# A change to a kernel

A Trainium2 kernel in raw Bass. Each change is traced through the code before it is run; then its result is given, and at the end why.

## The inputs

From the reference program:

~~~python
kernel_name = 'mk_decoder_postln_d1_seqx_r4_5f543e'
~~~

The reference program's inputs, by name, type and shape:

~~~text
x: float32 [4, 512, 512]
ctx_2048: float32 [4, 512, 512]
L0_attn_Wq: float32 [512, 512]
L0_attn_Wk: float32 [512, 512]
L0_attn_Wv: float32 [512, 512]
L0_attn_Wp: float32 [512, 512]
L0_xattn_w: float32 [512]
L0_xattn_u: float32 [512]
L0_ffn_gate_w: float32 [1408, 512]
L0_ffn_up_w: float32 [1408, 512]
L0_ffn_down_w: float32 [512, 1408]
L0_ffn_gate_s: float32 [1408]
L0_ffn_up_s: float32 [1408]
L0_ffn_down_s: float32 [512]
~~~

## The kernel

This version passes the check below. Parts that the changes do not touch are left out, as marked.

~~~python
from contextlib import ExitStack
from math import log, sqrt
import concourse.bass as bass
from concourse import mybir
F32 = mybir.dt.float32
F16 = mybir.dt.float16
ACT = mybir.ActivationFunctionType
ALU = mybir.AluOpType
AX = mybir.AxisListType
P = 128
B, T, C = 4, 512, 512
H, HD = 16, 32
INTER = 1408
NT = T // P
NC = C // P
NI = INTER // P
PAIRS = H // 2
UNITS = NT * H
T_LAG, V_LAG = 3, 5
QMAX = 127.0
EPS = 1e-5
ROUND = 1.5 * 2.0 ** 23
ROUND16 = 1024.0
KV_RANGE = 32.0
Y_RANGE = 256.0
X_RANGE = 1024.0
Q, K, V = 0, 1, 2
PROJECT_STEPS = 12
def due(value):
    return not isinstance(value, int) or value > 0
def decoder_layer(nc, x, ctxT, wT, decay, bonus, gateT, upT, downT, gate_s, up_s, down_s, out):
    with ExitStack() as stack:
        def sb(name, shape, dt=F32):
            return stack.enter_context(nc.sbuf_tensor(name, shape, dt))
        def sem(name):
            return stack.enter_context(nc.semaphore(name))
# ... lines 37 to 43 left out
        arena = sb("arena", [P, 12, C])
# ... lines 45 to 67 left out
        dec = sb("dec", [P, NC])
        bon = sb("bon", [P, NC])
        exp_dec = sb("exp_dec", [P, NC])
        bon_past = sb("bon_past", [P, NC])
        bon_now = sb("bon_now", [P, NC])
# ... lines 73 to 117 left out
        e_past, e_now, ev_past, ev_now, scan_p, scan_q = (arena[:, 2 * i:2 * i + 2, :] for i in range(6))
        vT = sb("vT", [P, NC, T])
# ... lines 120 to 126 left out
        banks = [stack.enter_context(nc.psum_tensor(f"bank{i}", [P, C], F32)) for i in range(2)]
        score_bank = stack.enter_context(nc.psum_tensor("score_bank", [P, 4, C], F32))
        turn_bank = stack.enter_context(nc.psum_tensor("turn_bank", [P, 2, C], F32))
        turn16 = turn_bank[:, :, :].bitcast(F16)
        FG, FU = banks
# ... lines 132 to 134 left out
        small_loaded = sem("small_loaded")
# ... lines 136 to 143 left out
        decay_exp = sem("decay_exp")
# ... lines 145 to 187 left out
        x1_ready = sem("x1_ready")
        x1T_done = sem("x1T_done")
        e_past_ready = sem("e_past_ready")
        e_now_ready = sem("e_now_ready")
        ev_past_ready = sem("ev_past_ready")
        ev_now_ready = sem("ev_now_ready")
        wkv_chunk_ready = sem("wkv_chunk_ready")
        wkvT_done = sem("wkvT_done")
        x2_ready = sem("x2_ready")
        x2_high_ready = sem("x2_high_ready")
        x2_pair_ready = sem("x2_pair_ready")
        x2T_done = sem("x2T_done")
        x2T_copied = sem("x2T_copied")
# ... lines 201 to 220 left out
        NW = 4
        def staged(m):
            return stage[:, m % 3, :].rearrange("p (k c) -> p k c", c=C)
        SLICES_A = NT + 2
        def project_banks(t):
            if isinstance(t, int) and t == NT - 1:
                return turn_bank[:, 0, :], turn_bank[:, 1, :]
            return FG[:], FU[:]
        def apart(engine, passed):
            engine.sem_inc(passed, 1)
        block = stack.enter_context(nc.Block())
        @block.sync
        def _(sp):
            sp.dma_start(x_in[:], xd[:, 0:NT, :]).then_inc(x_loaded, 16)
            for m in range(NW):
                if m >= 3:
                    sp.wait_ge(weight_ternary, m - 2)
                    sp.dma_start(dec[:], decay).then_inc(small_loaded, 16)
                    sp.dma_start(bon[:], bonus).then_inc(small_loaded, 16)
                    sp.dma_start(gs[:], gate_s).then_inc(small_loaded, 16)
                    sp.dma_start(us[:], up_s).then_inc(small_loaded, 16)
                    sp.dma_start(ds[:], down_s.partition_broadcast(P)).then_inc(small_loaded, 16)
                sp.dma_start(staged(m), wd[:, m, :, :]).then_inc(w_loaded[m], 16)
            sp.dma_start(vT[:], cd[:, 0:NC, :]).then_inc(ctx_loaded, 16)
            def store(b, t):
                sp.wait_ge(out_ready, b * NT + t + 1)
                sp.dma_start(od[:, bass.ds(b * NT + t, 1), :], o_tile[:, t % 2, :]).then_inc(out_stored[t % 2], 16)
            with sp.Fori(1, B) as b:
                if due(b * NT):
                    sp.wait_ge(x1_ready, b * NT)
                sp.dma_start(x_in[:], xd[:, bass.ds(b * NT, NT), :]).then_inc(x_loaded, 16)
                if due(b * NT):
                    sp.wait_ge(wkvT_done, b * NT)
                sp.dma_start(vT[:], cd[:, bass.ds(b * NC, NC), :]).then_inc(ctx_loaded, 16)
                for t in range(NT):
                    store(b - 1, t)
            for t in range(NT):
                store(B - 1, t)
            for stored in out_stored:
                sp.wait_ge(stored, 16 * B * NT // 2)
        @block.gpsimd
        def _(pool):
# ... lines 263 to 275 left out
            def reduce_gu():
                pool.wait_ge(gu_ready, 1)
                g.partition_all_reduce(gu_all[:], gu_max[:], P, bass.bass_isa.ReduceOp.max).then_inc(gu_all_ready, 1)
# ... lines 279 to 286 left out
            def attention_inputs(b):
                pool.wait_ge(gx_ready, b + 1)
                apart(pool, pool_passed)
                g.partition_all_reduce(gx_all[:], gx[:], P, bass.bass_isa.ReduceOp.max).then_inc(gx_all_ready, 1)
                round_x(b, 0)
                round_x(b, 1)
                for step in range(NT + 2):
                    if step + 2 < NT:
                        round_x(b, step + 2)
                    if step:
                        ffn_slice(b - 1, step - 1)
                    if step < NT:
                        t = step
                        pool.wait_ge(kv_high_ready, b * NT + t + 1)
                        for w, pair in enumerate((k_pair[:, t % 2], v_pair[:, t])):
                            last = g.tensor_tensor(pair[:, :, 1, :], kv_val[:, w * C:(w + 1) * C].rearrange("p (h d) -> p h d", d=HD),
                                                   pair[:, :, 0, :], ALU.subtract)
                        last.then_inc(kv_ready, 1)
                ffn_slice(b - 1, SLICES_A - 1)
            def unit(b, i):
                k = ring(i)
                pool.wait_ge(exp_done, number(b, i) + 1)
                if due(turn_number(b, i) - 3):
                    pool.wait_ge(turned, turn_number(b, i) - 3)
                apart(pool, pool_passed)
                g.tensor_scalar(w_int[:, k % 4, :], e127[:, k % 2, :], 1.0, ROUND16, ALU.mult,
                                ALU.add).then_inc(weights_rounded, 1)
            def attention(b):
                for i in range(H):
# ... lines 316 to 330 left out
                ffn_slice(b - 1, SLICES_A + 4)
            def project(b, t, step):
                n = b * NT + t
                if step == 8:
                    pool.wait_ge(y_high_ready, n + 1)
                    g.tensor_tensor(y_pair[:, C:], y_norm, y_pair[:, 0:C], ALU.subtract).then_inc(y_pair_ready, 1)
                if step == 15:
                    pool.wait_ge(z_val_ready, n + 1)
                    x1_row = x1_rows[:, bass.ds(t, 1), :].rearrange("p a c -> p (a c)")
                    x_row = x_in[:, bass.ds(t, 1), :].rearrange("p a c -> p (a c)")
                    g.tensor_tensor(x1_row, x1_row, x_row, ALU.add).then_inc(x1_sum_ready, 1)
            def root(which, n, t):
                pool.wait_ge(var_ready[which], n + 1)
                g.tensor_tensor(rstd[which][:, t % 2, :], var_eps[which][:, t % 2, :], minus_half[:],
                                ALU.pow).then_inc(rstd_ready[which], 1)
            def weigh_values(b, c):
                n = b * NC + c
                pool.wait_ge(e_past_ready, n + 1)
                g.tensor_tensor(ev_past[:, c % 2, :], e_past[:, c % 2, :], vT[:, c, :], ALU.mult).then_inc(ev_past_ready, 1)
                pool.wait_ge(e_now_ready, n + 1)
                g.tensor_tensor(ev_now[:, c % 2, :], e_now[:, c % 2, :], vT[:, c, :], ALU.mult).then_inc(ev_now_ready, 1)
            def x2_low(b, t):
                pool.wait_ge(x2_high_ready, b * NT + t + 1)
                g.tensor_tensor(x2_pair[:, t % 2, C:], x2_rows[:, t, :], x2_pair[:, t % 2, 0:C],
                                ALU.subtract).then_inc(x2_pair_ready, 1)
            def wkv(b):
                pool.wait_ge(ctx_loaded, (b + 1) * 16)
                weigh_values(b, 0)
                weigh_values(b, 1)
                for c in range(NC):
                    add_residual(b - 1, c)
                    if c:
                        third_root(b - 1, c - 1)
                    if c + 2 < NC:
                        weigh_values(b, c + 2)
                for t in range(NT):
                    root(0, b * 2 * NT + NT + t, t)
                    if t == 0:
                        third_root(b - 1, NT - 1)
                    if t >= 1:
                        x2_low(b, t - 1)
                x2_low(b, NT - 1)
            def ffn_slice(b, k):
                if isinstance(b, int) and b < 0:
                    return
                pool.wait_ge(hidden_high_ready, b * NI + k + 1)
                g.tensor_tensor(hT[:, k, 1, :], hidden, hT[:, k, 0, :], ALU.subtract).then_inc(hidden_pair_ready, 1)
            def add_residual(b, t):
                if isinstance(b, int) and b < 0:
                    return
                pool.wait_ge(down_read, b * NT + t + 1)
                g.tensor_tensor(o_tile[:, t % 2, :], o_tile[:, t % 2, :], x2_rows[:, t, :], ALU.add).then_inc(out_summed, 1)
            def third_root(b, t):
                if isinstance(b, int) and b < 0:
                    return
                root(1, b * NT + t, t)
            pool.wait_ge(w_loaded[V], 16)
            for (src, dst), loaded in zip(ffn_weights, ffn_loaded):
                g.dma_start(dst[:], src).then_inc(loaded, 16)
# ... lines 390 to 399 left out
            for t in range(NT):
                add_residual(B - 1, t)
                third_root(B - 1, t)
        @block.scalar
        def _(act):
            a = nc.scalar
            for m in range(NW):
                act.wait_ge(w_loaded[m], 16)
                if m >= 2:
                    act.wait_ge(weight_summed, m - 1)
                a.activation(w_abs[:, m % 2, :], stage[:, m % 3, :], ACT.Abs, accum_out=w_sum[:, m:m + 1]).then_inc(weight_summed, 1)
            act.wait_ge(constants, 1)
            act.wait_ge(small_loaded, 80)
            a.activation(exp_dec[:], dec[:], ACT.Exp).then_inc(decay_exp, 1)
            def shift_x(b, t):
                n = b * NT + t
                if t == 0:
                    act.wait_ge(x_scale_ready, b + 1)
                if due(n - 1):
                    act.wait_ge(x_rounded, n - 1)
                a.activation(x_shift[:, t % 2, :], x_in[:, t, :], ACT.Identity,
                             scale=xs[:, t:t + 1], bias=round_bias[:]).then_inc(x_shifted, 1)
            def copy_xT(b, t):
                n = b * NT + t
                act.wait_ge(xT_done, n + 1)
                if due(n - 1):
                    act.wait_ge(qkv_done, n - 1)
                a.copy(xT[:, t % 2, :], turn16[:, 0, 0:NC * P]).then_inc(xT_copied, 1)
            def attention_inputs(b):
                shift_x(b, 0)
                shift_x(b, 1)
                copy_xT(b, 0)
                for step in range(NT + 2):
                    if step + 1 < NT:
                        copy_xT(b, step + 1)
                    if step + 2 < NT:
                        shift_x(b, step + 2)
                    if step >= 2:
                        t = step - 2
                        act.wait_ge(qT_done, b * NT + t + 1)
                        a.copy(qT_even[0:P // 2, :, t * P:(t + 1) * P],
                               turn16[0:P // 2, 1, :].rearrange("p (j q) -> p j q", q=P))
                        a.copy(qT_odd[P // 2:, :, t * P:(t + 1) * P],
                               turn16[P // 2:, 1, :].rearrange("p (j q) -> p j q", q=P)).then_inc(qT_copied, 1)
                    if step:
                        hidden_high(b - 1, step - 1)
                    silu_gate(b - 1, step)
                    if step < NT:
                        t = step
                        n = b * NT + t
                        act.wait_ge(scaled_done, n + 1)
                        a.activation(scaled[:, t % 2, :], scaled[:, t % 2, :], ACT.Identity,
                                     bias=round_bias[:]).then_inc(qkv_shifted, 1)
                        act.wait_ge(kv_val_ready, n + 1)
                        if due(n - 1):
                            act.wait_ge(kT_done, n - 1)
                        for w, pair in enumerate((k_pair[:, t % 2], v_pair[:, t])):
                            last = a.copy(pair[:, :, 0, :], kv_val[:, w * C:(w + 1) * C].rearrange("p (h d) -> p h d", d=HD))
                        last.then_inc(kv_high_ready, 1)
                hidden_high(b - 1, SLICES_A - 1)
            def unit(b, i):
                k = ring(i)
                at = bass.ds(unit_index(i), 1)
                act.wait_ge(bias_done, number(b, i) + 1)
                if due(number(b, i) - 1):
                    act.wait_ge(weights_rounded, number(b, i) - 1)
                a.activation(e127[:, k % 2, :], score_bank[:, k % 4, :], ACT.Exp, bias=exp_bias[:, k % 4:k % 4 + 1],
                             scale=sc[:, at], accum_out=e_sum[:, at]).then_inc(exp_done, 1)
            def copy_y(b, i):
                act.wait_ge(turned, turn_number(b, i) + 3)
                if not (isinstance(i, int) and i >= UNITS - 2):
                    act.wait_ge(turned_copied, number(b, i) + 3)
                a.copy(y_raw[:, bass.ds(unit_index(i), 1), :].rearrange("p a d -> p (a d)"),
                       turn_bank[:, ring(i) % 2, C // 2:C // 2 + HD]).then_inc(y_copied, 1)
            def attention(b):
# ... lines 475 to 489 left out
                silu_gate(b - 1, SLICES_A + 1)
                project(b, NT - 1, 7)
                hidden_high(b - 1, SLICES_A + 1)
                project(b, NT - 1, 9)
                silu_gate(b - 1, SLICES_A + 2)
                hidden_high(b - 1, SLICES_A + 2)
                project(b, NT - 1, 14)
                silu_gate(b - 1, SLICES_A + 3)
                hidden_high(b - 1, SLICES_A + 3)
                silu_gate(b - 1, SLICES_A + 4)
                hidden_high(b - 1, SLICES_A + 4)
            def project(b, t, step):
                n = b * NT + t
                turned_y, product = project_banks(t)
                if step == 6:
                    act.wait_ge(y_scaled_done, n + 1)
                    a.activation(y_scaled, y_scaled, ACT.Identity, bias=round_bias[:]).then_inc(y_shifted, 1)
                if step == 7:
                    act.wait_ge(y_norm_ready, n + 1)
                    a.copy(y_pair[:, 0:C], y_norm).then_inc(y_high_ready, 1)
                if step == 9:
                    act.wait_ge(yT_done, n + 1)
                    a.copy(yT_pair, turned_y.bitcast(F16)).then_inc(yT_copied, 1)
                if step == 14:
                    act.wait_ge(z_quant_ready, n + 1)
                    a.activation(z_shift, product, ACT.Identity, scale=z_quant[:], bias=round_bias[:]).then_inc(z_shifted, 1)
            def wkv(b):
                for c in range(NC):
                    n = b * NC + c
                    act.wait_ge(x1T_done, n + 1)
                    if due(n - 1):
                        act.wait_ge(wkv_chunk_ready, n - 1)
                    a.activation(e_past[:, c % 2, :], score_bank[:, c, :], ACT.Exp,
                                 bias=bon_past[:, c:c + 1]).then_inc(e_past_ready, 1)
                    a.activation(e_now[:, c % 2, :], score_bank[:, c, :], ACT.Exp,
                                 bias=bon_now[:, c:c + 1]).then_inc(e_now_ready, 1)
                for t in range(NT + 1):
                    if t < NT:
                        n = b * NT + t
                        act.wait_ge(x2_ready, n + 1)
                        if due(n - 1):
                            act.wait_ge(x2T_done, n - 1)
                        a.copy(x2_pair[:, t % 2, 0:C], x2_rows[:, t, :]).then_inc(x2_high_ready, 1)
                    if t:
                        act.wait_ge(x2T_done, b * NT + t)
                        a.copy(x2T[:, :, (t - 1) * P:t * P],
                               score_bank[:, t - 1, :].bitcast(F16).rearrange("p (g q) -> p g q", q=P)).then_inc(x2T_copied, 1)
            def silu_gate(b, k):
                if isinstance(b, int) and b < 0:
                    return
                act.wait_ge(gate_done, b * NI + k + 1)
                if k:
                    act.wait_ge(hidden_ready, b * NI + k)
                a.activation(silu, FG[:], ACT.Silu, scale=gs_n[:, k:k + 1]).then_inc(silu_done, 1)
            def hidden_high(b, k):
                if isinstance(b, int) and b < 0:
                    return
                act.wait_ge(hidden_ready, b * NI + k + 1)
                a.copy(hT[:, k, 0, :], hidden).then_inc(hidden_high_ready, 1)
# ... lines 549 to 560 left out
                    hidden_high(B - 1, k - 1)
            hidden_high(B - 1, NI - 1)
        @block.tensor
        def _(pe):
            te = nc.tensor
            pe.wait_ge(constants, 1)
            for m in range(NW):
                pe.wait_ge(weight_summed, m + 1)
                if m >= 2:
                    pe.wait_ge(weight_ternary, m - 1)
                te.matmul((FG, FU)[m % 2][:, m:m + 1], ones[:], w_sum[:, m:m + 1], start=True, stop=True).then_inc(weight_total, 1)
            def attention_inputs(b):
                if not isinstance(b, int):
                    if due(b * NT):
                        pe.wait_ge(x2T_copied, b * NT)
                    if due(b * NT):
                        pe.wait_ge(x2_ready, b * NT)
                turn_x(b, 0)
                for step in range(NT + 2):
                    if step + 1 < NT:
                        turn_x(b, step + 1)
                    if step < NT:
                        t = step
                        n = b * NT + t
                        pe.wait_ge(xT_copied, n + 1)
                        if due(n):
                            pe.wait_ge(scaled_done, n)
                        if t == 0:
                            pe.wait_ge(weight_ternary, 3)
                        for w in (Q, K, V):
                            for c in range(NC):
                                last = te.matmul(score_bank[:, w, :], xT[:, t % 2, c * P:(c + 1) * P], ternT[:, w, c, :],
                                                 start=(c == 0), stop=(c == NC - 1))
                        last.then_inc(qkv_done, 1)
                    if step >= 2:
                        t = step - 2
                        n = b * NT + t
                        pe.wait_ge(kv_ready, n + 1)
                        if t == 0:
                            pe.wait_ge(xT_copied, (b + 1) * NT)
                        else:
                            pe.wait_ge(kT_copied, n)
                        for j in range(PAIRS):
                            last = te.transpose(turn16[:, 0, j * P:(j + 1) * P],
                                                k_pair[:, t % 2, 2 * j:2 * j + 2].rearrange("p h s d -> p (h s d)"), ident16[:])
                        last.then_inc(kT_done, 1)
                        pe.wait_ge(q_ready, n + 1)
                        if due(n):
                            pe.wait_ge(qT_copied, n)
                        for j in range(PAIRS):
                            last = te.transpose(turn16[:, 1, j * P:(j + 1) * P], q_int[:, t % 2, j * P:(j + 1) * P], ident16[:])
                        last.then_inc(qT_done, 1)
                    ffn_slice(b - 1, step)
            def turn_x(b, t):
                n = b * NT + t
                pe.wait_ge(x_rounded, n + 1)
                if due(n):
                    pe.wait_ge(xT_copied, n)
                if t == 0 and due(b * NT):
                    pe.wait_ge(kT_copied, b * NT)
                for c in range(NC):
                    last = te.transpose(turn16[:, 0, c * P:(c + 1) * P], x_int[:, t % 2, c * P:(c + 1) * P], ident16[:])
                last.then_inc(xT_done, 1)
# ... lines 624 to 652 left out
            def attention(b):
# ... lines 654 to 670 left out
                ffn_slice(b - 1, SLICES_A + 1)
                pe.wait_ge(y_copied, (b + 1) * UNITS)
                project(b, NT - 1, 8)
                project(b, NT - 1, 9)
                turn_x1(b, 0)
                ffn_slice(b - 1, SLICES_A + 2)
                for step in range(10, 14):
                    project(b, NT - 1, step)
                turn_x1(b, 1)
                ffn_slice(b - 1, SLICES_A + 3)
                turn_x1(b, 2)
                ffn_slice(b - 1, SLICES_A + 4)
                turn_x1(b, 3)
            def project(b, t, step):
                n = b * NT + t
                turned_y, product = project_banks(t)
                if step in (8, 9):
                    half = step - 8
                    pe.wait_ge((y_high_ready, y_pair_ready)[half], n + 1)
                    for g in range(half * NC, (half + 1) * NC):
                        last = te.transpose(turned_y.bitcast(F16)[:, g * P:(g + 1) * P], y_pair[:, g * P:(g + 1) * P], ident16[:])
                    if half:
                        last.then_inc(yT_done, 1)
                if 10 <= step < 14:
                    if step == 10:
                        pe.wait_ge(yT_copied, n + 1)
                        if isinstance(b, int):
                            pe.wait_ge(weight_ternary, NW)
                    for g in (2 * (step - 10), 2 * (step - 10) + 1):
                        last = te.matmul(product, yT_pair[:, g * P:(g + 1) * P], ternT[:, 3, g % NC, :],
                                         start=(g == 0), stop=(g == 2 * NC - 1))
                    if step == 13:
                        last.then_inc(proj_done, 1)
            def turn_x1(b, t):
                pe.wait_ge(x1_ready, b * NT + t + 1)
                for c in range(NC):
                    last = te.transpose(score_bank[:, c, t * P:(t + 1) * P], x1_rows[:, t, c * P:(c + 1) * P], ident32[:])
                    if t == NT - 1:
                        last.then_inc(x1T_done, 1)
            def wkv(b):
                for c in range(NC):
                    ffn_slice(b - 1, NI + c)
                pe.wait_ge(wkv_chunk_ready, (b + 1) * NC)
                for t in range(NT):
                    n = b * NT + t
                    if t < 2:
                        pe.wait_ge(z_shifted, (b + 1) * NT)
                    else:
                        if due(n - 1):
                            pe.wait_ge(x2_ready, n - 1)
                    for c in range(NC):
                        last = te.transpose(turn_bank[:, t % 2, c * P:(c + 1) * P], vT[:, c, t * P:(t + 1) * P], ident32[:])
                    last.then_inc(wkvT_done, 1)
                for t in range(NT):
                    n = b * NT + t
                    pe.wait_ge(x2_pair_ready, n + 1)
                    pe.wait_ge(e_now_ready, (b + 1) * NC)
                    bank = score_bank[:, t, :].bitcast(F16)
                    for g in range(2 * NC):
                        last = te.transpose(bank[:, g * P:(g + 1) * P], x2_pair[:, t % 2, g * P:(g + 1) * P], ident16[:])
                    last.then_inc(x2T_done, 1)
            def ffn_slice(b, k):
                if isinstance(b, int) and b < 0:
                    return
                if k < NI:
                    n = b * NI + k
                    if k == 0:
                        pe.wait_ge(x2T_copied, (b + 1) * NT)
                        for loaded in ffn_loaded:
                            pe.wait_ge(loaded, 16)
                    for bank, weights, done, free in ((FG, gT, gate_done, silu_done), (FU, uT, up_done, hidden_ready)):
                        if k:
                            if due(n):
                                pe.wait_ge(free, n)
                        for g in range(2 * NC):
                            last = te.matmul(bank[:], weights[:, g % NC, k * P:(k + 1) * P], x2T[:, g, :],
                                             start=(g == 0), stop=(g == 2 * NC - 1))
                        last.then_inc(done, 1)
                else:
                    t = k - NI
                    if t == 0:
                        pe.wait_ge(hidden_pair_ready, (b + 1) * NI)
                        pe.wait_ge(hidden_ready, (b + 1) * NI)
                        pe.wait_ge(silu_done, (b + 1) * NI)
                    if t >= 2:
                        if due(b * NT + t - 1):
                            pe.wait_ge(down_read, b * NT + t - 1)
                    for i in range(NI):
                        for half in range(2):
                            last = te.matmul((FG, FU)[t % 2][:], hT[:, i, half, t * P:(t + 1) * P], dT[:, i, :],
                                             start=(i == 0 and half == 0), stop=(i == NI - 1 and half == 1))
                    last.then_inc(down_done, 1)
# ... lines 763 to 772 left out
        def _(dve):
            v = nc.vector
            setup = [0]
            def in_setup(instruction):
                setup[0] += 1
                instruction.then_inc(setup_step, 1)
                dve.wait_ge(setup_step, setup[0])
# ... lines 780 to 813 left out
            def attention_inputs(b):
                dve.wait_ge(x_loaded, (b + 1) * 16)
                chain.done(v.tensor_reduce(xm[:], x_in[:], AX.X, ALU.max, apply_absolute_value=True))
                chain.done(v.tensor_scalar(xm[:], xm[:], EPS, None, ALU.max))
                chain.done(v.reciprocal(xr[:], xm[:]))
                v.tensor_scalar(xs[:], xr[:], QMAX, None, ALU.mult).then_inc(x_scale_ready, 1)
                v.tensor_reduce(gx[:], xm[:], AX.X, ALU.max).then_inc(gx_ready, 1)
                if isinstance(b, int):
                    quantise_qkv_weights()
                for w in (Q, K, V):
                    last = v.tensor_scalar(fw[:, w, :], xm[:], s127[:, w:w + 1], None, ALU.mult)
                chain.done(last)
                dve.wait_ge(gx_all_ready, b + 1)
                chain.done(v.reciprocal(gx_inv[:], gx_all[:]))
                v.tensor_scalar(kv_norm[:, 0:1], kv_unit[:, K:K + 1], gx_inv[:], None, ALU.mult)
                v.tensor_scalar(kv_norm[:, 1:2], kv_unit[:, V:V + 1], gx_inv[:], None, ALU.mult)
                v.tensor_scalar(c_score[:], gx_all[:], s_score[:], None, ALU.mult)
                chain.done(v.tensor_scalar(c_value[:], gx_all[:], s_value[:], None, ALU.mult))
                for step in range(NT + 2):
                    if step:
                        ffn_slice(b - 1, step - 1)
                    if step < NT:
                        scale_qkv(b, step)
                    if step >= 2:
                        t = step - 2
                        dve.wait_ge(kT_done, b * NT + t + 1)
                        v.tensor_copy(kT[:, :, t * P:(t + 1) * P],
                                      turn16[:, 0, :].rearrange("p (j q) -> p j q", q=P)).then_inc(kT_copied, 1)
                    if step < NT:
                        quantise_qkv(b, step)
                    if isinstance(b, int) and step == NT - 1:
                        quantise_projection()
                ffn_slice(b - 1, SLICES_A - 1)
# ... lines 847 to 864 left out
            def quantise_qkv(b, t):
# ... lines 866 to 875 left out
                v.scalar_tensor_tensor(out=kv_val.rearrange("p (g d) -> p g d", d=HD),
                                       in0=r[:, C:].rearrange("p (g d) -> p g d", d=HD), scalar=-ROUND,
                                       in1=kv_step[:].unsqueeze(2).to_broadcast([P, 2 * H, HD]),
                                       op0=ALU.add, op1=ALU.mult).then_inc(kv_val_ready, 1)
            def row_max(b, i):
                k = ring(i)
                dve.wait_ge(scores_done, number(b, i) + 1)
                v.tensor_reduce(neg_max[:, k % 4:k % 4 + 1], score_bank[:, k % 4, :], AX.X, ALU.max,
                                negate=True).then_inc(max_done, 1)
            def row_bias(b, i):
                k = ring(i)
                dve.wait_ge(max_done, number(b, i) + 1)
                v.tensor_scalar(exp_bias[:, k % 4:k % 4 + 1], neg_max[:, k % 4:k % 4 + 1],
                                sc[:, bass.ds(unit_index(i), 1)], log(QMAX),
                                ALU.mult, ALU.add).then_inc(bias_done, 1)
            def unturn(b, i):
                r = ring(i) % 2
                dve.wait_ge(turned, turn_number(b, i) + 1)
                v.tensor_scalar(wT_int[:, r, :], turn16[:, r, 0:T], -ROUND16, None, ALU.add).then_inc(turned_copied, 1)
            def attention(b):
                for i in range(H):
# ... lines 897 to 918 left out
                normalise_x1(b, 0)
                ffn_slice(b - 1, SLICES_A + 1)
                normalise_x1(b, 1)
                measure_x1(b, 2)
                ffn_slice(b - 1, SLICES_A + 2)
                normalise_x1(b, 2)
                project(b, NT - 1, 14)
                ffn_slice(b - 1, SLICES_A + 3)
                project(b, NT - 1, 15)
                measure_x1(b, 3)
                normalise_x1(b, 3)
                ffn_slice(b - 1, SLICES_A + 4)
            def measure_x1(b, t):
                dve.wait_ge(x1_sum_ready, b * NT + t + 1)
                measure(0, t, x1_rows[:, t, :], EPS, 1.0)
            def normalise_x1(b, t):
                normalise(0, b * 2 * NT + t, t, x1_rows[:, t, :], x1_rows[:, t, :], x1_ready)
            def project(b, t, step):
                n = b * NT + t
                by_head = lambda a: a.rearrange("p (h d) -> p h d", d=HD)
                if step == 4:
                    dve.wait_ge(exp_done, b * UNITS + (t + 1) * H)
                    chain.done(v.reciprocal(y_scale[:], e_sum[:, bass.ds(t * H, H)]))
                    chain.done(v.tensor_scalar(y_scale[:], y_scale[:], c_value[:], None, ALU.mult))
                if step == 5:
                    dve.wait_ge(y_copied, b * UNITS + (t + 1) * H)
                    y = y_raw[:, bass.ds(t * H, H), :]
                    chain.done(v.tensor_reduce(y_max[:], y, AX.X, ALU.max, apply_absolute_value=True))
                    chain.done(v.tensor_tensor(y_real[:], y_max[:], y_scale[:], ALU.mult))
                    chain.done(v.tensor_scalar(y_real[:], y_real[:], EPS, None, ALU.max))
                    v.tensor_reduce(y_top[:], y_real[:], AX.X, ALU.max)
                    chain.done(v.reciprocal(y_inv[:], y_real[:]))
                    v.tensor_scalar(z_step[:], y_top[:], s_proj[:], None, ALU.mult)
                    v.reciprocal(y_topinv[:], y_top[:])
                    chain.done(v.scalar_tensor_tensor(out=y_quant[:], in0=y_inv[:], scalar=QMAX, in1=y_scale[:],
                                                      op0=ALU.mult, op1=ALU.mult))
                    v.tensor_tensor(by_head(y_scaled), y, y_quant[:].unsqueeze(2).to_broadcast([P, H, HD]),
                                    ALU.mult).then_inc(y_scaled_done, 1)
                    chain.done(v.tensor_scalar(y_rel[:], y_real[:], y_topinv[:], Y_RANGE, ALU.mult, ALU.mult))
                if step == 7:
                    dve.wait_ge(y_shifted, n + 1)
                    v.scalar_tensor_tensor(out=by_head(y_norm), in0=by_head(y_scaled), scalar=-ROUND,
                                           in1=y_rel[:].unsqueeze(2).to_broadcast([P, H, HD]),
                                           op0=ALU.add, op1=ALU.mult).then_inc(y_norm_ready, 1)
                if step == 14:
                    dve.wait_ge(proj_done, n + 1)
                    product = project_banks(t)[1]
                    chain.done(v.tensor_reduce(z_max[:], product, AX.X, ALU.max, apply_absolute_value=True))
                    chain.done(v.tensor_scalar(z_real[:], z_max[:], z_step[:], EPS, ALU.mult, ALU.max))
                    chain.done(v.reciprocal(z_inv[:], z_real[:]))
                    v.tensor_scalar(z_quant[:], z_inv[:], QMAX, z_step[:], ALU.mult, ALU.mult).then_inc(z_quant_ready, 1)
                    chain.done(v.tensor_scalar(z_deq[:], z_real[:], 1.0 / QMAX, None, ALU.mult))
                if step == 15:
                    dve.wait_ge(z_shifted, n + 1)
                    v.tensor_scalar(x1_rows[:, bass.ds(t, 1), :].rearrange("p a c -> p (a c)"), z_shift, -ROUND, z_deq[:],
                                    ALU.add, ALU.mult).then_inc(z_val_ready, 1)
            def measure(which, t, src, eps, factor):
                r = t % 2
                chain.done(v.bn_stats(stats[which][:, r, :], src))
# ... lines 978 to 981 left out
            def normalise(which, n, t, src, dst, signal):
                r = t % 2
                dve.wait_ge(rstd_ready[which], n + 1)
                v.tensor_scalar(dst, src, mean_var[which][:, r, 0:1], rstd[which][:, r, :], ALU.subtract,
                                ALU.mult).then_inc(signal, 1)
            def scans(b, c):
                n = b * NC + c
                r = c % 2
                a_row = exp_dec[:, c:c + 1].to_broadcast([P, T])
                dve.wait_ge(ev_past_ready, n + 1)
                v.tensor_tensor_scan(scan_q[:, r, :], a_row, e_past[:, r, :], 0.0, ALU.mult, ALU.add)
                chain.done(v.tensor_tensor_scan(scan_p[:, r, :], a_row, ev_past[:, r, :], 0.0, ALU.mult, ALU.add))
                dve.wait_ge(ev_now_ready, n + 1)
                v.tensor_tensor(scan_q[:, r, 0:T - 1], scan_q[:, r, 0:T - 1], e_now[:, r, 1:], ALU.add)
                chain.done(v.tensor_tensor(ev_now[:, r, 1:], scan_p[:, r, 0:T - 1], ev_now[:, r, 1:], ALU.add))
                chain.done(v.reciprocal(scan_q[:, r, 0:T - 1], scan_q[:, r, 0:T - 1]))
                v.tensor_tensor(vT[:, c, 1:], ev_now[:, r, 1:], scan_q[:, r, 0:T - 1], ALU.mult).then_inc(wkv_chunk_ready, 1)
            def wkv(b):
                for c in range(NC):
                    if c >= 2:
                        third_normalise(b - 1, c - 2)
                    scans(b, c)
                    scale_down(b - 1, c)
                    if c >= 1:
                        third_measure(b - 1, c - 1)
                for t in range(NT + 1):
                    if t < NT:
                        xt = x2_rows[:, t, :]
                        if t == 0 and not isinstance(b, int):
                            dve.wait_ge(out_summed, b * NT)
                        dve.wait_ge(wkvT_done, b * NT + t + 1)
                        chain.done(v.tensor_tensor(xt, x1_rows[:, t, :], turn_bank[:, t % 2, :], ALU.add))
                        measure(0, t, xt, EPS, X_RANGE ** -2)
                    if t == 0:
                        third_measure(b - 1, NT - 1)
                        third_normalise(b - 1, NT - 2)
                    else:
                        xt = x2_rows[:, t - 1, :]
                        normalise(0, b * 2 * NT + NT + t - 1, t - 1, xt, xt, x2_ready)
                    if t == 1:
                        third_normalise(b - 1, NT - 1)
            def ffn_slice(b, k):
                if isinstance(b, int) and b < 0:
                    return
                n = b * NI + k
                dve.wait_ge(up_done, n + 1)
                dve.wait_ge(silu_done, n + 1)
                if k:
                    dve.wait_ge(hidden_pair_ready, n)
                v.scalar_tensor_tensor(out=hidden, in0=FU[:], scalar=us_n[:, k:k + 1], in1=silu,
                                       op0=ALU.mult, op1=ALU.mult).then_inc(hidden_ready, 1)
            def scale_down(b, t):
                if isinstance(b, int) and b < 0:
                    return
                dve.wait_ge(down_done, b * NT + t + 1)
                if t >= 2:
                    dve.wait_ge(out_stored[t % 2], (b * (NT // 2) + t // 2) * 16)
                v.tensor_tensor(o_tile[:, t % 2, :], (FG, FU)[t % 2][:], ds[:], ALU.mult).then_inc(down_read, 1)
            def third_measure(b, t):
                if isinstance(b, int) and b < 0:
                    return
                dve.wait_ge(out_summed, b * NT + t + 1)
                measure(1, t, o_tile[:, t % 2, :], EPS * X_RANGE ** 2, 1.0)
            def third_normalise(b, t):
                if isinstance(b, int) and b < 0:
                    return
                o = o_tile[:, t % 2, :]
                normalise(1, b * NT + t, t, o, o, out_ready)
            attention_inputs(0)
            attention(0)
            ffn_scales()
            dve.wait_ge(decay_exp, 1)
            wkv(0)
            first = chain.passed()
# ... lines 1056 to 1069 left out
    def __init__(self, engine, semaphore):
        self.engine, self.semaphore, self.base, self.count = engine, semaphore, 0, 0
    def start(self, base):
        self.base, self.count = base, 0
    def passed(self):
        return self.base + self.count
    def done(self, instruction):
        self.count += 1
        instruction.then_inc(self.semaphore, 1)
        self.engine.wait_ge(self.semaphore, self.passed())
class Unit:
    def __init__(self, t, i):
        self.t, self.i = t, i
def before(i, n):
    return Unit(i.t, i.i - n) if isinstance(i, Unit) else i - n
def ring(i):
    return i.i % H if isinstance(i, Unit) else i % H
def unit_index(i):
    return i.t * H + i.i if isinstance(i, Unit) else i
def number(b, i):
    return b * UNITS + unit_index(i)
def turn_number(b, i):
    return b * (UNITS + 2) + unit_index(i)
def tile_of(i):
    return i.t + i.i // H if isinstance(i, Unit) else i // H
def kernel(**inputs):
# ... lines 1096 to 1098 left out
    def a(name):
        return np.asarray(inputs[name])
    def columns(v):
        return np.ascontiguousarray(v.reshape(-1, P).T)
# ... lines 1103 to 1116 left out
    aps = [nc.dram_tensor(n, v.shape, F32, kind="ExternalInput").ap() for n, v in arrays.items()]
    out = nc.dram_tensor("out", (B, T, C), F32, kind="ExternalOutput").ap()
# ... lines 1119 to 1121 left out
~~~

## The check

Each version is built for the chip and then run in the instruction-level simulator with its race detector on. The run must end, and the outputs must be finite and agree with the reference within bounds. A version can fail by a data race, a semaphore race, a deadlock, NaN or inf, wrong values, a read of memory that it has not written, or a refusal by the build. The simulator fills memory that was never written with NaN and refuses most reads of bytes that still belong to an earlier tile. The race detector takes semaphore waits and drains, with what follows from them, as order. Queue order serves between TensorE's matmuls and transposes, except in the row-tile case below; on another engine it does not order a compute instruction's write after an earlier compute instruction's read, whatever the distance. It also counts as data races, when nothing orders them, two engines on one PSUM bank and 32-partition quadrant, reads included; two matmuls from different row tiles of one tiling mode into one bank and quadrant; and two Pool instructions in which different Q7 cores both read or both write the same 16 partitions, the cores being counted from each operand's start partition. A wait on an engine's compute instruction covers its earlier compute instructions. Most reads of SBUF or PSUM bytes last written under another tensor's name are refused, padding included.

## Change 1, to the kernel above

~~~diff
--- before.py
+++ after.py
@@ -191,6 +191,11 @@
         e_now_ready = sem("e_now_ready")
         ev_past_ready = sem("ev_past_ready")
         ev_now_ready = sem("ev_now_ready")
+        denominator_ready = sem("denominator_ready")
+        numerator_ready = sem("numerator_ready")
+        log_ready = sem("log_ready")
+        first_reciprocal = sem("first_reciprocal")
+        reciprocal_checked = sem("reciprocal_checked")
         wkv_chunk_ready = sem("wkv_chunk_ready")
         wkvT_done = sem("wkvT_done")
         x2_ready = sem("x2_ready")
@@ -349,20 +354,31 @@
                 g.tensor_tensor(ev_past[:, c % 2, :], e_past[:, c % 2, :], vT[:, c, :], ALU.mult).then_inc(ev_past_ready, 1)
                 pool.wait_ge(e_now_ready, n + 1)
                 g.tensor_tensor(ev_now[:, c % 2, :], e_now[:, c % 2, :], vT[:, c, :], ALU.mult).then_inc(ev_now_ready, 1)
+            def check_denominators(b, c):
+                pool.wait_ge(first_reciprocal, b * NC + c + 1)
+                g.tensor_tensor(e_now[:, c % 2, 1:], scan_q[:, c % 2, 0:T - 1], e_past[:, c % 2, 1:],
+                                ALU.mult).then_inc(reciprocal_checked, 1)
             def x2_low(b, t):
                 pool.wait_ge(x2_high_ready, b * NT + t + 1)
                 g.tensor_tensor(x2_pair[:, t % 2, C:], x2_rows[:, t, :], x2_pair[:, t % 2, 0:C],
                                 ALU.subtract).then_inc(x2_pair_ready, 1)
             def wkv(b):
                 pool.wait_ge(ctx_loaded, (b + 1) * 16)
-                weigh_values(b, 0)
-                weigh_values(b, 1)
-                for c in range(NC):
-                    add_residual(b - 1, c)
+                for c in range(0, NC, 2):
+                    weigh_values(b, c)
+                    weigh_values(b, c + 1)
                     if c:
                         third_root(b - 1, c - 1)
-                    if c + 2 < NC:
-                        weigh_values(b, c + 2)
+                    add_residual(b - 1, c)
+                    check_denominators(b, c)
+                    if c:
+                        third_root(b - 1, c)
+                        add_residual(b - 1, c + 1)
+                        check_denominators(b, c + 1)
+                    else:
+                        check_denominators(b, c + 1)
+                        add_residual(b - 1, c + 1)
+                        third_root(b - 1, c)
                 for t in range(NT):
                     root(0, b * 2 * NT + NT + t, t)
                     if t == 0:
@@ -403,14 +419,14 @@
         @block.scalar
         def _(act):
             a = nc.scalar
-            for m in range(NW):
+            def sum_weight(m):
                 act.wait_ge(w_loaded[m], 16)
                 if m >= 2:
                     act.wait_ge(weight_summed, m - 1)
                 a.activation(w_abs[:, m % 2, :], stage[:, m % 3, :], ACT.Abs, accum_out=w_sum[:, m:m + 1]).then_inc(weight_summed, 1)
+            for m in (Q, K, V):
+                sum_weight(m)
             act.wait_ge(constants, 1)
-            act.wait_ge(small_loaded, 80)
-            a.activation(exp_dec[:], dec[:], ACT.Exp).then_inc(decay_exp, 1)
             def shift_x(b, t):
                 n = b * NT + t
                 if t == 0:
@@ -456,6 +472,10 @@
                         for w, pair in enumerate((k_pair[:, t % 2], v_pair[:, t])):
                             last = a.copy(pair[:, :, 0, :], kv_val[:, w * C:(w + 1) * C].rearrange("p (h d) -> p h d", d=HD))
                         last.then_inc(kv_high_ready, 1)
+                    if isinstance(b, int) and step == NT - 1:
+                        sum_weight(NW - 1)
+                        act.wait_ge(small_loaded, 80)
+                        a.activation(exp_dec[:], dec[:], ACT.Exp).then_inc(decay_exp, 1)
                 hidden_high(b - 1, SLICES_A - 1)
             def unit(b, i):
                 k = ring(i)
@@ -493,7 +513,7 @@
                 project(b, NT - 1, 9)
                 silu_gate(b - 1, SLICES_A + 2)
                 hidden_high(b - 1, SLICES_A + 2)
-                project(b, NT - 1, 14)
+                project(b, NT - 1, 13)
                 silu_gate(b - 1, SLICES_A + 3)
                 hidden_high(b - 1, SLICES_A + 3)
                 silu_gate(b - 1, SLICES_A + 4)
@@ -510,19 +530,26 @@
                 if step == 9:
                     act.wait_ge(yT_done, n + 1)
                     a.copy(yT_pair, turned_y.bitcast(F16)).then_inc(yT_copied, 1)
-                if step == 14:
+                if step == 13:
                     act.wait_ge(z_quant_ready, n + 1)
                     a.activation(z_shift, product, ACT.Identity, scale=z_quant[:], bias=round_bias[:]).then_inc(z_shifted, 1)
             def wkv(b):
-                for c in range(NC):
-                    n = b * NC + c
-                    act.wait_ge(x1T_done, n + 1)
-                    if due(n - 1):
-                        act.wait_ge(wkv_chunk_ready, n - 1)
-                    a.activation(e_past[:, c % 2, :], score_bank[:, c, :], ACT.Exp,
-                                 bias=bon_past[:, c:c + 1]).then_inc(e_past_ready, 1)
-                    a.activation(e_now[:, c % 2, :], score_bank[:, c, :], ACT.Exp,
-                                 bias=bon_now[:, c:c + 1]).then_inc(e_now_ready, 1)
+                for pair in range(0, NC, 2):
+                    for c in (pair, pair + 1):
+                        n = b * NC + c
+                        act.wait_ge(x1T_done, n + 1)
+                        if due(n - 1):
+                            act.wait_ge(wkv_chunk_ready, n - 1)
+                        a.activation(e_past[:, c % 2, :], score_bank[:, c, :], ACT.Exp,
+                                     bias=bon_past[:, c:c + 1]).then_inc(e_past_ready, 1)
+                        a.activation(e_now[:, c % 2, :], score_bank[:, c, :], ACT.Exp,
+                                     bias=bon_now[:, c:c + 1]).then_inc(e_now_ready, 1)
+                    for c in (pair, pair + 1):
+                        act.wait_ge(denominator_ready, b * NC + c + 1)
+                        a.activation(e_now[:, c % 2, 1:], scan_q[:, c % 2, 0:T - 1], ACT.Ln).then_inc(log_ready, 1)
+                    for c in (pair, pair + 1):
+                        act.wait_ge(log_ready, b * NC + c + 1)
+                        a.activation(e_past[:, c % 2, 1:], e_now[:, c % 2, 1:], ACT.Exp, scale=-1.0).then_inc(first_reciprocal, 1)
                 for t in range(NT + 1):
                     if t < NT:
                         n = b * NT + t
@@ -564,11 +591,13 @@
         def _(pe):
             te = nc.tensor
             pe.wait_ge(constants, 1)
-            for m in range(NW):
+            def total_weight(m):
                 pe.wait_ge(weight_summed, m + 1)
                 if m >= 2:
                     pe.wait_ge(weight_ternary, m - 1)
                 te.matmul((FG, FU)[m % 2][:, m:m + 1], ones[:], w_sum[:, m:m + 1], start=True, stop=True).then_inc(weight_total, 1)
+            for m in (Q, K, V):
+                total_weight(m)
             def attention_inputs(b):
                 if not isinstance(b, int):
                     if due(b * NT):
@@ -611,6 +640,8 @@
                             last = te.transpose(turn16[:, 1, j * P:(j + 1) * P], q_int[:, t % 2, j * P:(j + 1) * P], ident16[:])
                         last.then_inc(qT_done, 1)
                     ffn_slice(b - 1, step)
+                    if isinstance(b, int) and step == NT - 1:
+                        total_weight(NW - 1)
             def turn_x(b, t):
                 n = b * NT + t
                 pe.wait_ge(x_rounded, n + 1)
@@ -674,8 +705,8 @@
                 project(b, NT - 1, 9)
                 turn_x1(b, 0)
                 ffn_slice(b - 1, SLICES_A + 2)
-                for step in range(10, 14):
-                    project(b, NT - 1, step)
+                project(b, NT - 1, 10)
+                project(b, NT - 1, 11)
                 turn_x1(b, 1)
                 ffn_slice(b - 1, SLICES_A + 3)
                 turn_x1(b, 2)
@@ -691,15 +722,15 @@
                         last = te.transpose(turned_y.bitcast(F16)[:, g * P:(g + 1) * P], y_pair[:, g * P:(g + 1) * P], ident16[:])
                     if half:
                         last.then_inc(yT_done, 1)
-                if 10 <= step < 14:
+                if step in (10, 11):
                     if step == 10:
                         pe.wait_ge(yT_copied, n + 1)
                         if isinstance(b, int):
                             pe.wait_ge(weight_ternary, NW)
-                    for g in (2 * (step - 10), 2 * (step - 10) + 1):
+                    for g in range((step - 10) * NC, (step - 9) * NC):
                         last = te.matmul(product, yT_pair[:, g * P:(g + 1) * P], ternT[:, 3, g % NC, :],
                                          start=(g == 0), stop=(g == 2 * NC - 1))
-                    if step == 13:
+                    if step == 11:
                         last.then_inc(proj_done, 1)
             def turn_x1(b, t):
                 pe.wait_ge(x1_ready, b * NT + t + 1)
@@ -922,9 +953,9 @@
                 measure_x1(b, 2)
                 ffn_slice(b - 1, SLICES_A + 2)
                 normalise_x1(b, 2)
+                project(b, NT - 1, 12)
+                ffn_slice(b - 1, SLICES_A + 3)
                 project(b, NT - 1, 14)
-                ffn_slice(b - 1, SLICES_A + 3)
-                project(b, NT - 1, 15)
                 measure_x1(b, 3)
                 normalise_x1(b, 3)
                 ffn_slice(b - 1, SLICES_A + 4)
@@ -960,7 +991,7 @@
                     v.scalar_tensor_tensor(out=by_head(y_norm), in0=by_head(y_scaled), scalar=-ROUND,
                                            in1=y_rel[:].unsqueeze(2).to_broadcast([P, H, HD]),
                                            op0=ALU.add, op1=ALU.mult).then_inc(y_norm_ready, 1)
-                if step == 14:
+                if step == 12:
                     dve.wait_ge(proj_done, n + 1)
                     product = project_banks(t)[1]
                     chain.done(v.tensor_reduce(z_max[:], product, AX.X, ALU.max, apply_absolute_value=True))
@@ -968,7 +999,7 @@
                     chain.done(v.reciprocal(z_inv[:], z_real[:]))
                     v.tensor_scalar(z_quant[:], z_inv[:], QMAX, z_step[:], ALU.mult, ALU.mult).then_inc(z_quant_ready, 1)
                     chain.done(v.tensor_scalar(z_deq[:], z_real[:], 1.0 / QMAX, None, ALU.mult))
-                if step == 15:
+                if step == 14:
                     dve.wait_ge(z_shifted, n + 1)
                     v.tensor_scalar(x1_rows[:, bass.ds(t, 1), :].rearrange("p a c -> p (a c)"), z_shift, -ROUND, z_deq[:],
                                     ALU.add, ALU.mult).then_inc(z_val_ready, 1)
@@ -992,18 +1023,38 @@
                 v.tensor_tensor_scan(scan_q[:, r, :], a_row, e_past[:, r, :], 0.0, ALU.mult, ALU.add)
                 chain.done(v.tensor_tensor_scan(scan_p[:, r, :], a_row, ev_past[:, r, :], 0.0, ALU.mult, ALU.add))
                 dve.wait_ge(ev_now_ready, n + 1)
-                v.tensor_tensor(scan_q[:, r, 0:T - 1], scan_q[:, r, 0:T - 1], e_now[:, r, 1:], ALU.add)
-                chain.done(v.tensor_tensor(ev_now[:, r, 1:], scan_p[:, r, 0:T - 1], ev_now[:, r, 1:], ALU.add))
-                chain.done(v.reciprocal(scan_q[:, r, 0:T - 1], scan_q[:, r, 0:T - 1]))
-                v.tensor_tensor(vT[:, c, 1:], ev_now[:, r, 1:], scan_q[:, r, 0:T - 1], ALU.mult).then_inc(wkv_chunk_ready, 1)
+                v.tensor_tensor(scan_q[:, r, 0:T - 1], scan_q[:, r, 0:T - 1], e_now[:, r, 1:],
+                                ALU.add).then_inc(denominator_ready, 1)
+                v.tensor_tensor(ev_now[:, r, 1:], scan_p[:, r, 0:T - 1], ev_now[:, r, 1:],
+                                ALU.add).then_inc(numerator_ready, 1)
+            def divide(b, c):
+                n = b * NC + c
+                r = c % 2
+                dve.wait_ge(numerator_ready, n + 1)
+                dve.wait_ge(first_reciprocal, n + 1)
+                chain.done(v.scalar_tensor_tensor(out=ev_now[:, r, 1:], in0=ev_now[:, r, 1:], scalar=-1.0,
+                                                  in1=e_past[:, r, 1:], op0=ALU.mult, op1=ALU.mult))
+                dve.wait_ge(reciprocal_checked, n + 1)
+                v.scalar_tensor_tensor(out=vT[:, c, 1:], in0=e_now[:, r, 1:], scalar=-2.0, in1=ev_now[:, r, 1:],
+                                       op0=ALU.add, op1=ALU.mult).then_inc(wkv_chunk_ready, 1)
             def wkv(b):
-                for c in range(NC):
-                    if c >= 2:
-                        third_normalise(b - 1, c - 2)
-                    scans(b, c)
-                    scale_down(b - 1, c)
-                    if c >= 1:
-                        third_measure(b - 1, c - 1)
+                scans(b, 0)
+                scans(b, 1)
+                scale_down(b - 1, 0)
+                divide(b, 0)
+                divide(b, 1)
+                scale_down(b - 1, 1)
+                third_measure(b - 1, 0)
+                scans(b, 2)
+                third_normalise(b - 1, 0)
+                third_measure(b - 1, 1)
+                scans(b, 3)
+                third_normalise(b - 1, 1)
+                scale_down(b - 1, 2)
+                divide(b, 2)
+                third_measure(b - 1, 2)
+                scale_down(b - 1, 3)
+                divide(b, 3)
                 for t in range(NT + 1):
                     if t < NT:
                         xt = x2_rows[:, t, :]
~~~

### Trace

1. The hunks in order.
 - Five semaphores added: `denominator_ready`, `numerator_ready`, `log_ready`, `first_reciprocal`, `reciprocal_checked`.
 - Pool: new `check_denominators` (reads `scan_q`, `e_past`; writes `e_now`), and `wkv` reordered in pairs.
 - ACT: `sum_weight(3)` and the `exp_dec` activation move into `attention_inputs(0)`, step 3; project step 14 becomes 13; `wkv` gains Ln and Exp passes.
 - PE: `total_weight(3)` moves to step 3; project steps 10..13 become 10 and 11.
 - DVE: project 14/15 become 12/14; the reciprocal in `scans` is replaced by `divide`; `wkv` is written out by hand.

2. Arithmetic. With d in `scan_q`, ACT puts ln d in `e_now` and y = exp(-ln d) in `e_past`. Pool puts d*y in `e_now`. DVE makes `ev_now` = -num*y, then (d*y - 2)*(-num*y) = num*y*(2 - d*y). That is one Newton step on 1/d with the right sign. Indices: `e_now[.., 1:]` is paired with `scan_q[.., 0:T-1]`, 511 columns each, as in the old add. The denominators are sums of exponentials, hence positive for Ln. Even a y off by 1e-4 leaves about 1e-8. The values agree.

3. Can ACT's Ln overwrite `e_now` while it is still read? Its readers are pool's `ev_now` multiply and DVE's add. DVE waits `ev_now_ready` n+1 before the add, and the add increments `denominator_ready`, which ACT awaits. Both are covered. Exp into `e_past`: its readers were `scan_q`'s scan (earlier DVE, completed through `chain.done`) and pool's `ev_past` (before `ev_past_ready`). The same wait covers them. ACT reading its own Ln output waits on `log_ready`, which covers the read-after-write.

4. Pool's check writes `e_now` after `first_reciprocal` n+1, so after Exp read `e_now`. Its `scan_q` input came from the add that ACT had awaited, and the order carries over. Both inputs start at partition 0, so each Q7 core keeps its own 16 partitions.

5. `divide` on DVE: it waits `numerator_ready` for its own earlier write, then `first_reciprocal` for `e_past`. Its first product goes through `chain.done`, and `reciprocal_checked` precedes the `e_now` read. The Trainium skill warns that the per-op drain does not make same-engine read-after-write safe; here explicit waits stand at each such pair.

6. Slot reuse, chunk 2 on r=0. ACT waits `wkv_chunk_ready` n-1: for n=2 that is 1, `divide(0)` finished. That divide had awaited pool's check and ACT's passes, so `e_past`, `e_now` and `scan_q` of slot 0 are free. Pool's `ev_past`/`ev_now` writes for chunk 2 follow `e_past_ready` 3. `scans(2)` writes `scan_q[0]` and `scan_p[0]` after `ev_past_ready` 3; the numerator that read `scan_p` was awaited. For n=3 the value is 2. For the next batch, n=4 waits 3 (chunk 2, same slot 0) and n=5 waits 4. These close.

7. Does the hand order deadlock for b >= 1? DVE `scans` 0 and 1 need pool's first two weighings, which need ACT chunks 0 and 1. `scale_down(0)` needs `down_done`; then pool does `add_residual(0)`, checks 0 and 1. ACT's Ln needs only both denominators. `divide` 0 and 1 pass, `scale_down(1)` lets `add_residual(1)` go, `third_measure(0)` lets `third_root(0)` go. Pool then weighs 2 and 3 before `third_root(1)`. DVE: `scans(2)`, `third_normalise(0)` (root 0 done), `third_measure(1)` (residual 1 done), `scans(3)`, `third_normalise(1)`. `third_root(1)` needs only `third_measure(1)`, already past.

8. Second half: `scale_down(2)` waits `out_stored[0]`, issued by SP after `third_normalise(0)`. `divide(2)` needs check 2, behind `add_residual(2)`, whose `down_read` came from `scale_down(2)`. `third_measure(2)` frees `third_root(2)`; `scale_down(3)` frees `add_residual(3)`; check 3 then serves `divide(3)`. PE's down slices 2 and 3 need `down_read` 1 and 2 only. For b=0 the third steps return and the rest runs. No cycle.

9. Two-slot statistics: `third_measure(2)` reuses slot 0 after `third_normalise(0)`, with the `chain.done` of `third_measure(1)` between, which covers the earlier read. `third_root(2)` writes `rstd[1]` slot 0 after `var_ready` from DVE, later than the normalise. Slot 1 is reused after `divide(2)`. The remaining lines of `measure` are left out. `o_tile` slot 0 is rewritten after `out_stored[0]`.

10. Project renumbering. Old: PE 13, DVE 14, ACT 14, DVE 15, pool 15. New: PE 11, DVE 12, ACT 13, DVE 14, pool 15. Each consumer step is now at least one above its producer, so no wait is tighter. PE's ranges: step 10 gives g=0..3, step 11 g=4..7; start at 0, stop at 7, `proj_done` at 11. The loop of `attention` is left out; the printed last-tile calls use matching numbers on ACT, PE and DVE. `chain.done` per tile stays 2+6+4 = 12, equal to `PROJECT_STEPS`.

11. Setup move. At step 3 PE finishes k and q transposes of tile 1 before `total_weight(3)`. ACT reaches `sum_weight(3)` after `scaled_done` 4 and `kv_val_ready` 4; DVE posts these before `quantise_projection()`. ACT's `qT_done` 2 comes from PE before its new wait. The load of weight 3 needs `weight_ternary` 1 only. No circle. PE writes FU column 3 after `weight_ternary` 2, so column 1 has been read; project writes FU after `weight_ternary` NW. The first batch's `ffn_slice` returns.

12. `exp_dec` is used after DVE's `dve.wait_ge(decay_exp, 1)`, and that activation still precedes `attention(0)` on ACT. Does `w_abs` share bytes with something live at step 3? Its declaration is left out; no printed line shows sharing. `stage` slot 0 was already live until `quantise_projection()`.

13. Do `chain` totals still match? `wkv` now has 2 per chunk plus measures instead of 3. `first = chain.passed()` is counted, while the loop's base is in left-out lines, so no fault can be drawn from it.

14. Legality: all new operands are fp32 SBUF, from partition 0. ACT has an immediate scale -1.0, DVE takes two SBUF tensors with an immediate, Pool touches no PSUM. Five semaphores are a small addition.

15. Weighing: no printed line gives a failure. The riskiest new access is ACT's Ln over `e_now`, closed by DVE's `ev_now_ready` wait ahead of `denominator_ready`. The residual doubt lies in `w_abs` placement and the chain base in unseen lines. The forecast is a pass.

Verdict before the run: it passes the check (chance of passing: 80 in 100).

### Result

The version passed the check.

## Why change 1 passed

A near version failed with a data race:

~~~text
RaceCondition: Single-core race (core 0)
WRITE(arena) without proper synchronization with prior op READ(arena) which is DVE instruction #388, but this WRITE is only synchronized with DVE instructions through #387.
Prior Instruction I-5970 : DVE TensorTensor out=[dt.float32@arena_set+3585:[[6144, 128], [1, 511]]] in=[dt.float32@arena_set+4608:[[6144, 128], [1, 511]], dt.float32@arena_set+3585:[[6144, 128], [1, 511]]] op=AluOpType.add  update:S[numerator_ready]++1
[cut]
~~~

From that version to this one:

~~~diff
--- before.py
+++ after.py
@@ -357,5 +357,5 @@
             def check_denominators(b, c):
                 pool.wait_ge(first_reciprocal, b * NC + c + 1)
-                g.tensor_tensor(scan_p[:, c % 2, 1:], scan_q[:, c % 2, 0:T - 1], e_past[:, c % 2, 1:],
+                g.tensor_tensor(e_now[:, c % 2, 1:], scan_q[:, c % 2, 0:T - 1], e_past[:, c % 2, 1:],
                                 ALU.mult).then_inc(reciprocal_checked, 1)
             def x2_low(b, t):
@@ -1036,5 +1036,5 @@
                                                   in1=e_past[:, r, 1:], op0=ALU.mult, op1=ALU.mult))
                 dve.wait_ge(reciprocal_checked, n + 1)
-                v.scalar_tensor_tensor(out=vT[:, c, 1:], in0=scan_p[:, r, 1:], scalar=-2.0, in1=ev_now[:, r, 1:],
+                v.scalar_tensor_tensor(out=vT[:, c, 1:], in0=e_now[:, r, 1:], scalar=-2.0, in1=ev_now[:, r, 1:],
                                        op0=ALU.add, op1=ALU.mult).then_inc(wkv_chunk_ready, 1)
             def wkv(b):
~~~

The easiest place to break is Pool's write in `check_denominators`. Its only wait, `pool.wait_ge(first_reciprocal, b * NC + c + 1)`, reaches DVE through ACT's Exp, Ln and `denominator_ready`, which rides on the denominator add. DVE issues the numerator add after that, and for the odd chunks of batch 0 nothing Pool awaits covers it. Even chunks are covered, since ACT runs both Ln passes of a pair, and so awaits the odd chunk's denominator add, before either reciprocal Exp; in later batches Pool's `down_read` waits in `add_residual` also cover the numerator adds.

The near version wrote `scan_p[:, c % 2, 1:]`. In `arena`, `scan_p` slot 1 starts at 9 * 512 = 4608 and `ev_now` slot 1 from column 1 at 7 * 512 + 1 = 3585. These are the inputs of I-5970, the add that posts `numerator_ready`, so it is the chunk-1 or chunk-3 numerator add. It is DVE #388, while the write is ordered only through #387, likely the denominator add. The writer is cut from the message, but Pool's check is the only write that the two versions place differently.

Here Pool writes `e_now` instead. Its earlier accesses are ACT's first Exp, Pool's own `ev_now` multiply and the denominator add, all done by the time `denominator_ready` is posted, then ACT's Ln and reciprocal Exp, done before `first_reciprocal`. `divide` reads it after `reciprocal_checked`.

The deciding rule comes from the check as described and the message: a wait on a compute instruction covers that instruction and the earlier compute instructions on that engine, not later ones.

The trace in hindsight. The forecast was right. Steps 3 and 4 decided it: the denominator add reads `e_now` before `denominator_ready`, and Pool writes only after Exp has read it. The trace did not point out that the numerator add stands outside that chain, which is the near version's fault; it also ranked ACT's Ln as riskiest rather than Pool's write.

Recounted: 2+6+4 = 12 chain increments per projection, 2 per chunk in `wkv` against 3 before, and chunk waits 1, 2, 3 and 4.

Steps 9, 10, 12 and 13 leaned on left-out lines. For the checker the pass settles the doubts about `w_abs` placement and the chain base; it settles nothing about a chip.

To carry over. When a helper engine's result is put into a reused buffer, list that buffer's readers on every engine and check that the awaited increment comes at or after each one; in the near version a wait on the denominator add left the numerator add, issued next on the same engine, uncovered in batch 0's odd chunks.
